# A change to a kernel

A Trainium2 kernel in Tile. Each change is traced through the code before it is run; then its result is given, and at the end why.

## The inputs

From the reference program:

~~~python
kernel_name = 'mk_seq_postln_d1_jaxref_r4_6c9aba'
~~~

The reference program's inputs, by name, type and shape:

~~~text
L0_attn_x: float32 [1, 4096, 256]
L0_attn_Wq: float32 [256, 256]
L0_attn_bq: float32 [256]
L0_attn_Wk: float32 [256, 64]
L0_attn_bk: float32 [64]
L0_attn_Wv: float32 [256, 64]
L0_attn_bv: float32 [64]
L0_attn_Wo: float32 [256, 256]
L0_attn_bo: float32 [256]
L0_ffn_W_r: float32 [256, 256]
L0_ffn_W_k: float32 [256, 256]
L0_ffn_W_v: float32 [256, 256]
L0_ffn_mu_r: float32 [256]
L0_ffn_mu_k: float32 [256]
~~~

## The kernel

This version passes the check below. Lines that stand in the diff are not repeated here, as marked.

~~~python
from collections import deque
from contextlib import ExitStack
import concourse.bass as bass
import concourse.tile as tile
from concourse import mybir
from concourse.masks import make_identity
from concourse._compat import with_exitstack
F32 = mybir.dt.float32
BF16 = mybir.dt.bfloat16
AF = mybir.ActivationFunctionType
# ... lines 11 to 24 stand in the diff
    tc: tile.TileContext,
    x,
    Wq,
    bq,
    Wk,
    bk,
    Wv,
    bv,
    Wo,
    bo,
    W_r,
    W_k,
    W_v,
    mu_r,
    mu_k,
    out,
):
    nc = tc.nc
    _, S, D = x.shape
# ... lines 44 to 63 stand in the diff
        nc.sync.dma_start(
            out=xtiles[c],
            in_=x2[c * T : (c + 1) * T, :].rearrange("(b p) d -> p b d", p=P),
        )
    load_x(0)
    def load_w(w, n, name):
        t = wload.tile([P, C2, n], F32, tag=f"w{n}", name=name)
        nc.sync.dma_start(out=t, in_=w.rearrange("(c p) n -> p c n", p=P))
        return t
    ident = const.tile([P, P], F32, tag="ident", name="ident")
# ... lines 74 to 151 stand in the diff
                nc.tensor.transpose(
# ... lines 153 to 162 stand in the diff
        ps = ps_m.tile([P, C2, 2, P], F32, tag="m", name=f"xT_ps_{c}_{b2}")
        for ch in range(C2):
            for b in range(2):
                nc.tensor.transpose(
                    ps[:, ch, b, :],
                    xtiles[c][:, 2 * b2 + b, ch * P : (ch + 1) * P],
                    ident,
                )
        nc.vector.tensor_copy(
# ... lines 172 to 310 stand in the diff
        for b in range(2):
            st = small.tile([P, 6], F32, tag="st", name=f"st_{name}_{b}")
            nc.vector.bn_stats(st, src[:, b, :])
            nc.vector.bn_aggr(mv[:, b, :], st)
        ve = small.tile([P, 2], F32, tag="ve", name=f"ve_{name}")
        nc.gpsimd.tensor_scalar(ve, mv[:, :, 1], EPS, None, ALU.add)
        rstd = small.tile([P, 2], F32, tag="rstd", name=f"rstd_{name}")
        nc.gpsimd.tensor_tensor(rstd, ve, nhalf, ALU.pow)
        for b in range(2):
            nc.vector.tensor_scalar(
                dst[:, b, :],
                src[:, b, :],
                mv[:, b, 0:1],
                rstd[:, b : b + 1],
# ... lines 325 to 366 stand in the diff
            if c == 0:
# ... lines 368 to 412 stand in the diff
        for b in range(2):
            t0 = (2 * b2 + b) * P
            for ch in range(C2):
                nc.tensor.matmul(
                    ps[:, b, :],
                    xr[c][:, ch, t0 : t0 + P],
                    wrT[:, ch, :],
# ... lines 420 to 431 stand in the diff
            t0 = (2 * b2 + b) * P
            for ch in range(C2):
                nc.tensor.matmul(
                    ps[:, b, :],
                    kact[c][:, ch, t0 : t0 + P],
                    wvT[:, ch, :],
                    start=(ch == 0),
# ... lines 439 to 445 stand in the diff
        t0 = c * T + b2 * 2 * P
# ... lines 447 to 504 stand in the diff
    "L0_attn_bq",
    "L0_attn_Wk",
    "L0_attn_bk",
    "L0_attn_Wv",
    "L0_attn_bv",
    "L0_attn_Wo",
    "L0_attn_bo",
    "L0_ffn_W_r",
    "L0_ffn_W_k",
    "L0_ffn_W_v",
    "L0_ffn_mu_r",
    "L0_ffn_mu_k",
]
def kernel(**inputs):
    import numpy as np
    import concourse.bacc as bacc
    from concourse.bass_utils import run_bass_kernel_spmd
    nc = bacc.Bacc("TRN2", target_bir_lowering=False, num_devices=1)
    arrays, args = {}, []
    for name in _INS:
        a = np.ascontiguousarray(inputs[name])
        arrays[f"in_{name}"] = a
        args.append(
            nc.dram_tensor(
                f"in_{name}", a.shape, mybir.dt.from_np(a.dtype), kind="ExternalInput"
            ).ap()
        )
    out = nc.dram_tensor("out_0", inputs["L0_attn_x"].shape, F32, kind="ExternalOutput").ap()
    with tile.TileContext(nc) as tc:
        postln_block(tc, *args, out)
    r = run_bass_kernel_spmd(nc, [arrays], core_ids=[0])
    return r.results[0]["out_0"]
~~~

## The check

Each version is built for the chip and then run in the instruction-level simulator with its race detector on. The run must end, and the outputs must be finite and agree with the reference within bounds. A version can fail by a data race, a semaphore race, a deadlock, NaN or inf, wrong values, a read of memory that it has not written, or a refusal by the build. The simulator fills memory that was never written with NaN and refuses most reads of bytes that still belong to an earlier tile. Tile gives a tile its slot at its first write; tiles of one tag take their slots in the order in which the code first writes them, while other ready work may be reordered; a deadlock over slots is found when the kernel is built.

## Change 1, to the kernel above

~~~diff
--- before.py
+++ after.py
@@ -11,14 +11,16 @@
 ALU = mybir.AluOpType
 AX = mybir.AxisListType
 PSUM = bass.MemoryType.PSUM
+PE = mybir.EngineType.PE
 P = 128
 NG = 4
 GS = 4
 DH = 16
-NH = NG * GS
+NS = 4
+Q = 32
+W = P + Q
 NEG = -(2.0**30)
 EPS = 1e-5
-Z_MIN = -87.0
 @with_exitstack
 def postln_block(
     ctx: ExitStack,
@@ -44,20 +46,21 @@
     T = 512
     NB = T // P
     NCH = S // T
+    NBLK = S // P
     C2 = D // P
     KV = NG * DH
     x2 = x.rearrange("o s d -> (o s) d")
     out2 = out.rearrange("o s d -> (o s) d")
     const = ctx.enter_context(tc.tile_pool(name="const", bufs=1))
-    wload = ctx.enter_context(tc.tile_pool(name="wload", bufs=2))
-    xin = ctx.enter_context(tc.tile_pool(name="xin", bufs=4))
+    wload = ctx.enter_context(tc.tile_pool(name="wload", bufs=3))
+    xin = ctx.enter_context(tc.tile_pool(name="xin", bufs=3))
     chunk = ctx.enter_context(tc.tile_pool(name="chunk", bufs=2))
-    pair = ctx.enter_context(tc.tile_pool(name="pair", bufs=3))
-    prob = ctx.enter_context(tc.tile_pool(name="prob", bufs=3))
+    pair = ctx.enter_context(tc.tile_pool(name="pair", bufs=2))
+    prob = ctx.enter_context(tc.tile_pool(name="prob", bufs=4))
     small = ctx.enter_context(tc.tile_pool(name="small", bufs=6))
-    ps_sc = ctx.enter_context(tc.tile_pool(name="ps_sc", bufs=2, space=PSUM))
-    ps_tr = ctx.enter_context(tc.tile_pool(name="ps_tr", bufs=2, space=PSUM))
+    ps_sc = ctx.enter_context(tc.tile_pool(name="ps_sc", bufs=3, space=PSUM))
     ps_m = ctx.enter_context(tc.tile_pool(name="ps_m", bufs=2, space=PSUM))
+    ctx.enter_context(tc.manual_schedule(engines={PE}))
     xtiles = {}
     def load_x(c):
         xtiles[c] = xin.tile([P, NB, D], F32, tag="x", name=f"x_{c}")
@@ -74,78 +77,99 @@
     make_identity(nc, ident)
     wq_l = load_w(Wq, D, "wq_l")
     wk_l = load_w(Wk, KV, "wk_l")
-    wq = const.tile([P, C2, NH, 32], F32, tag="wq", name="wq")
-    nc.vector.memset(wq, 0.0)
+    wv_l = load_w(Wv, KV, "wv_l")
+    wq = const.tile([P, C2, GS // 2, NG, 32], F32, tag="wq", name="wq")
+    wkv = const.tile([P, C2, NG, 2, DH], F32, tag="wkv", name="wkv")
     for c in range(C2):
-        nc.vector.tensor_copy(
-            wq[:, c, :, 0:DH], wq_l[:, c, :].rearrange("p (h d) -> p h d", d=DH)
-        )
-    wk = const.tile([P, C2, NG, GS, 32], F32, tag="wk", name="wk")
-    nc.vector.memset(wk, 0.0)
-    for c in range(C2):
-        for r in range(GS):
+        for rp in range(GS // 2):
             nc.vector.tensor_copy(
-                wk[:, c, :, r, 0:DH], wk_l[:, c, :].rearrange("p (g d) -> p g d", d=DH)
-            )
-    wv = const.tile([P, C2, KV], F32, tag="wv", name="wv")
-    nc.sync.dma_start(out=wv, in_=Wv.rearrange("(c p) n -> p c n", p=P))
-    bqT = const.tile([P, NG], F32, tag="bqT", name="bqT")
-    bkT = const.tile([P, NG], F32, tag="bkT", name="bkT")
-    nc.gpsimd.memset(bqT, 0.0)
-    nc.gpsimd.memset(bkT, 0.0)
+                wq[:, c, rp, :, :],
+                wq_l[:, c, :].rearrange("p (g r x) -> p r g x", g=NG, x=32)[:, rp],
+            )
+        for i, wl in enumerate((wk_l, wv_l)):
+            nc.vector.tensor_copy(
+                wkv[:, c, :, i, :], wl[:, c, :].rearrange("p (g d) -> p g d", d=DH)
+            )
+    bqT = const.tile([P, GS // 2], F32, tag="bqT", name="bqT")
+    bkT = const.tile([P, 1], F32, tag="bkT", name="bkT")
     muT = const.tile([P, 2, C2], F32, tag="muT", name="muT")
-    bv_b = const.tile([P, KV], F32, tag="bv_b", name="bv_b")
     bo_b = const.tile([P, D], F32, tag="bo_b", name="bo_b")
     with nc.allow_non_contiguous_dma(reason="small per-partition vectors, once"):
-        for r in range(GS):
+        for g in range(NG):
             nc.scalar.dma_start(
-                out=bqT[32 * r : 32 * r + DH, :],
-                in_=bq.rearrange("(g r d) -> r d g", g=NG, r=GS)[r],
-            )
-            nc.scalar.dma_start(
-                out=bkT[32 * r : 32 * r + DH, :],
-                in_=bk.rearrange("(g d) -> d g", g=NG),
-            )
+                out=bqT[32 * g : 32 * (g + 1), :],
+                in_=bq.rearrange("(g r x) -> g x r", g=NG, x=32)[g],
+            )
+            for i, bias in enumerate((bk, bv)):
+                nc.scalar.dma_start(
+                    out=bkT[32 * g + DH * i : 32 * g + DH * (i + 1), :],
+                    in_=bias.rearrange("(g d o) -> g d o", g=NG, o=1)[g],
+                )
         nc.scalar.dma_start(out=muT[:, 0, :], in_=mu_r.rearrange("(c p) -> p c", p=P))
         nc.scalar.dma_start(out=muT[:, 1, :], in_=mu_k.rearrange("(c p) -> p c", p=P))
-        nc.scalar.dma_start(out=bv_b, in_=bv.partition_broadcast(P))
         nc.scalar.dma_start(out=bo_b, in_=bo.partition_broadcast(P))
-    nmuT = const.tile([P, 2, C2], F32, tag="nmuT", name="nmuT")
-    nc.vector.tensor_scalar(nmuT, muT, -1.0, 1.0, ALU.mult, ALU.add)
-    wo = const.tile([P, C2, D], F32, tag="wo", name="wo")
-    nc.sync.dma_start(out=wo, in_=Wo.rearrange("(c p) n -> p c n", p=P))
-    ffn_l = [load_w(w, D, n) for w, n in ((W_r, "wr_l"), (W_k, "wk2_l"))]
-    ident16 = const.tile([P, P], BF16, tag="ident16", name="ident16")
-    nc.gpsimd.tensor_copy(ident16, ident)
+    bqs = const.tile([P, GS // 2], F32, tag="bqs", name="bqs")
+    nc.vector.tensor_scalar(bqs, bqT, DH**-0.5, None, ALU.mult)
+    wo = const.tile([P, 2, D], F32, tag="wo", name="wo")
+    for g in range(NG):
+        nc.sync.dma_start(
+            out=wo[32 * g : 32 * (g + 1), :, :],
+            in_=Wo[64 * g : 64 * (g + 1), :].rearrange("(rp x) n -> x rp n", x=32),
+        )
+    ffn_l = [
+        load_w(w, D, n) for w, n in ((W_r, "wr_l"), (W_k, "wk2_l"), (W_v, "wv2_l"))
+    ]
     nhalf = const.tile([P, 2], F32, tag="nhalf", name="nhalf")
     nc.gpsimd.memset(nhalf, -0.5)
-    m32 = const.tile([P, 2 * P], F32, tag="m32", name="m32")
-    nc.gpsimd.memset(m32, 0.0)
-    nc.gpsimd.affine_select(
-        out=m32,
-        in_=m32,
-        pattern=[[1, 2 * P]],
-        compare_op=ALU.is_gt,
-        fill=NEG,
-        base=0,
-        channel_multiplier=-1,
-    )
-    nc.gpsimd.affine_select(
-        out=m32,
-        in_=m32,
-        pattern=[[-1, 2 * P]],
-        compare_op=ALU.is_ge,
-        fill=NEG,
-        base=P,
-        channel_multiplier=1,
-    )
-    mask = const.tile([P, 2, 2 * P], BF16, tag="mask", name="mask")
-    mask0 = const.tile([P, 2, 2 * P], BF16, tag="mask0", name="mask0")
-    for m in (mask, mask0):
-        for b in range(2):
-            nc.gpsimd.tensor_copy(m[:, b, :], m32)
-    nc.gpsimd.memset(mask0[:, 0, 0:P], NEG)
-    def transposed_weight(wl, name):
+    a32 = const.tile([P, 2, W], F32, tag="a32", name="a32")
+    identR = const.tile([P, GS, Q], BF16, tag="identR", name="identR")
+    for r in range(GS):
+        for g in range(NG):
+            nc.vector.tensor_copy(
+                identR[32 * g : 32 * (g + 1), r, :],
+                ident[32 * g : 32 * (g + 1), 32 * g : 32 * (g + 1)],
+            )
+    maskM = const.tile([P, 2, 2, Q], BF16, tag="maskM", name="maskM")
+    mask0 = const.tile([P, NS, W], BF16, tag="mask0", name="mask0")
+    nc.gpsimd.memset(a32, 0.0)
+    for g in range(NG):
+        part = a32[32 * g : 32 * (g + 1), 0, :]
+        nc.gpsimd.affine_select(
+            out=part,
+            in_=part,
+            pattern=[[1, W]],
+            compare_op=ALU.is_gt,
+            fill=NEG,
+            base=0,
+            channel_multiplier=-1,
+        )
+        nc.gpsimd.affine_select(
+            out=part,
+            in_=part,
+            pattern=[[-1, W]],
+            compare_op=ALU.is_ge,
+            fill=NEG,
+            base=P,
+            channel_multiplier=1,
+        )
+    for u in range(2):
+        nc.vector.tensor_copy(
+            maskM[:, u, :, :],
+            a32[:, 0, :].rearrange("p (w x) -> p w x", x=Q)[:, 0:5:4, :],
+        )
+    for s in range(NS):
+        nc.vector.tensor_copy(mask0[:, s, :], a32[:, 0, :])
+        nc.vector.memset(mask0[:, s, 0 : P - Q * s], NEG)
+    kT = const.tile([P, P + S], F32, tag="kT", name="kT")
+    nc.gpsimd.memset(kT[:, 0:P], 0.0)
+    vA = const.tile([P, NBLK, NG, 32], F32, tag="vA", name="vA")
+    nc.gpsimd.memset(vA[:, :, :, DH:32], 1.0)
+    ones = const.tile([P, T], F32, tag="ones", name="ones")
+    nc.gpsimd.memset(ones, 1.0)
+    nms = [const.tile([P, 2, NG, NS], F32, tag=f"nm{i}", name=f"nm{i}") for i in range(3)]
+    for t in nms:
+        nc.gpsimd.memset(t, 0.0)
+    def transposed_weight(wl, name, scale=1.0):
         ps = ps_m.tile([P, C2, C2, P], F32, tag="m", name=f"{name}_ps")
         for o in range(C2):
             for i in range(C2):
@@ -153,10 +177,9 @@
                     ps[:, i, o, :], wl[:, o, i * P : (i + 1) * P], ident
                 )
         wt = const.tile([P, C2, D], F32, tag=name, name=name)
-        nc.scalar.copy(wt, ps.rearrange("p i o n -> p i (o n)"))
+        nc.scalar.mul(wt, ps.rearrange("p i o n -> p i (o n)"), scale)
         return wt
-    qT, kT, vA = {}, {}, {}
-    xT = {}
+    qT, xT = {}, {}
     def pre_transpose(c, b2):
         if b2 == 0:
             xT[c] = chunk.tile([P, C2, T], F32, tag="xT", name=f"xT_{c}")
@@ -172,139 +195,177 @@
             xT[c][:, :, b2 * 2 * P : (b2 + 1) * 2 * P],
             ps.rearrange("p c b n -> p c (b n)"),
         )
-    def pre_q(c, g):
-        if g == 0:
-            qT[c] = chunk.tile([P, NG, T], F32, tag="qT", name=f"qT_{c}")
-        ps = ps_m.tile([P, T], F32, tag="m", name=f"q_ps_{c}_{g}")
+    def pre_q(c, rp):
+        if rp == 0:
+            qT[c] = chunk.tile([P, NB, NS, GS, Q], F32, tag="qT", name=f"qT_{c}", bufs=3)
+        ps = ps_m.tile([P, T], F32, tag="m", name=f"q_ps_{c}_{rp}")
         for ch in range(C2):
             nc.tensor.matmul(
                 ps,
-                wq[:, ch, GS * g : GS * (g + 1), :].rearrange("p h d -> p (h d)"),
+                wq[:, ch, rp, :, :].rearrange("p g x -> p (g x)"),
                 xT[c][:, ch, :],
                 start=(ch == 0),
                 stop=(ch == C2 - 1),
             )
-        nc.vector.tensor_scalar(
-            qT[c][:, g, :], ps, bqT[:, g : g + 1], DH**-0.5, ALU.add, ALU.mult
-        )
-    def pre_k(c, g):
-        if g == 0:
-            kT[c] = chunk.tile([P, NG, P + T], F32, tag="kT", name=f"kT_{c}")
-            if c == 0:
-                nc.gpsimd.memset(kT[c][:, :, 0:P], 0.0)
-            else:
-                nc.gpsimd.tensor_copy(kT[c][:, :, 0:P], kT[c - 1][:, :, T : T + P])
-        ps = ps_m.tile([P, T], F32, tag="m", name=f"k_ps_{c}_{g}")
+        nc.scalar.activation(
+            qT[c][:, :, :, 2 * rp, :].rearrange("p b s i -> p (b s) i"),
+            ps.rearrange("p (b i) -> p b i", i=Q),
+            AF.Identity,
+            bias=bqs[:, rp : rp + 1],
+            scale=DH**-0.5,
+        )
+        for g in range(NG):
+            nc.sync.dma_start(
+                out=qT[c][32 * g : 32 * g + DH, :, :, 2 * rp + 1, :],
+                in_=qT[c][32 * g + DH : 32 * (g + 1), :, :, 2 * rp, :],
+            )
+    def pre_kv(c):
+        ps = ps_m.tile([P, T], F32, tag="m", name=f"k_ps_{c}")
         for ch in range(C2):
             nc.tensor.matmul(
                 ps,
-                wk[:, ch, g, :, :].rearrange("p h d -> p (h d)"),
+                wkv[:, ch, :, :, :].rearrange("p g i d -> p (g i d)"),
                 xT[c][:, ch, :],
                 start=(ch == 0),
                 stop=(ch == C2 - 1),
             )
         nc.scalar.activation(
-            kT[c][:, g, P : P + T], ps, AF.Identity, bias=bkT[:, g : g + 1]
+            kT[:, P + c * T : P + (c + 1) * T], ps, AF.Identity, bias=bkT[:, 0:1]
         )
     def pre_v(c):
-        vA[c] = chunk.tile([P, NB + 1, NG, DH + 1], F32, tag="vA", name=f"vA_{c}")
-        nc.gpsimd.memset(vA[c][:, 1:, :, DH : DH + 1], 1.0)
-        if c == 0:
-            nc.gpsimd.memset(vA[c][:, 0, :, :], 0.0)
-        else:
-            nc.gpsimd.tensor_copy(vA[c][:, 0, :, :], vA[c - 1][:, NB, :, :])
-        ps = ps_m.tile([P, NB, KV], F32, tag="m", name=f"v_ps_{c}")
+        ps = ps_m.tile([P, NB, NG, 2, DH], F32, tag="m", name=f"v_ps_{c}")
+        cols = slice(P + c * T, P + (c + 1) * T)
         for b in range(NB):
-            for ch in range(C2):
+            k0 = P + (c * NB + b) * P
+            nc.tensor.transpose(
+                ps[:, b, :, :, :].rearrange("p g i d -> p (g i d)"),
+                kT[:, k0 : k0 + P],
+                ident,
+            )
+        nc.vector.tensor_copy(
+            vA[:, c * NB : (c + 1) * NB, :, 0:DH], ps[:, :, :, 1, :]
+        )
+        nc.sync.dma_start(out=kT[DH : P : 32, cols], in_=ones[DH : P : 32, :])
+    def pre_tasks(c):
+        yield lambda: (pre_transpose(c, 0), pre_transpose(c, 1))
+        yield lambda: pre_kv(c)
+        for rp in range(GS // 2):
+            yield lambda rp=rp: pre_q(c, rp)
+        yield lambda: pre_v(c)
+    def maxima(b, h):
+        c, blk = divmod(b, NB)
+        sc = [
+            ps_sc.tile([P, 2, T], F32, tag="sc", name=f"sm_{b}_{h}_{i}") for i in range(2)
+        ]
+        for g in range(NG):
+            dst = sc[g // 2][:, g % 2, 0 : 2 * W]
+            g0 = 32 * g
+            if b == 0:
                 nc.tensor.matmul(
-                    ps[:, b, :],
-                    xT[c][:, ch, b * P : (b + 1) * P],
-                    wv[:, ch, :],
-                    start=(ch == 0),
-                    stop=(ch == C2 - 1),
-                )
-        for b in range(NB):
-            nc.vector.tensor_tensor(
-                vA[c][:, b + 1, :, 0:DH],
-                ps[:, b, :].rearrange("p (g d) -> p g d", d=DH),
-                bv_b.rearrange("p (g d) -> p g d", d=DH),
-                ALU.add,
-            )
-    def pre_tasks(c):
-        for b2 in range(NB // 2):
-            yield lambda b2=b2: pre_transpose(c, b2)
+                    dst,
+                    identR[g0 : g0 + 32, :, :].rearrange("p r i -> p (r i)"),
+                    mask0[g0 : g0 + 32, 2 * h : 2 * h + 2, :].rearrange("p s t -> p (s t)"),
+                    start=True,
+                    stop=False,
+                    skip_group_check=True,
+                )
+            else:
+                nc.tensor.matmul(
+                    dst.rearrange("p (u w x) -> p u w x", u=2, x=Q)[:, :, 0:5:4, :],
+                    identR[g0 : g0 + 32, :, :].rearrange("p r i -> p (r i)"),
+                    maskM[g0 : g0 + 32, :, :, :],
+                    start=True,
+                    stop=False,
+                    skip_group_check=True,
+                )
+        for u in range(2):
+            s = 2 * h + u
+            k0 = b * P + s * Q
+            for g in range(NG):
+                g0 = 32 * g
+                nc.tensor.matmul(
+                    sc[g // 2][:, g % 2, u * W : (u + 1) * W],
+                    qT[c][g0 : g0 + DH, blk, s, :, :].rearrange("p r i -> p (r i)"),
+                    kT[g0 : g0 + DH, k0 : k0 + W],
+                    start=False,
+                    stop=(u == 1),
+                    skip_group_check=True,
+                )
+        nm = nms[b % 3]
+        for i in range(2):
+            nc.vector.tensor_reduce(
+                nm[:, 0, 2 * i : 2 * i + 2, 2 * h : 2 * h + 2],
+                sc[i][:, :, 0 : 2 * W].rearrange("p g (u t) -> p g u t", u=2),
+                AX.X,
+                ALU.max,
+                negate=True,
+            )
+        if h == 1:
+            nmT = small.tile([P, Q], F32, tag="nmT", name=f"nmT_{b}")
+            nc.vector.transpose(nmT, nm.rearrange("p z g s -> p (z g s)"))
+            for r in range(GS):
+                nc.sync.dma_start(
+                    out=qT[c][DH : P : 32, blk, :, r, :],
+                    in_=nmT[32 * r : 32 * r + NG * NS, :],
+                )
+    prT = {}
+    def weights(b, role):
+        c, blk = divmod(b, NB)
+        prT[b, role] = prob.tile([P, NG, T], F32, tag="prT", name=f"prT_{b}_{role}")
+        kb = b - role
+        sc = [
+            ps_sc.tile([P, 2, T], F32, tag="sc", name=f"sw_{b}_{role}_{i}")
+            for i in range(2)
+        ]
         for g in range(NG):
-            yield lambda g=g: (pre_q(c, g), pre_k(c, g))
-        yield lambda: pre_v(c)
-    att = {}
-    def scores(c, b2, g, hp):
-        sc = ps_sc.tile([P, 2, 2, 2 * P], F32, tag="sc", name=f"sc_{c}_{b2}_{g}_{hp}")
-        m = mask0 if c == 0 and b2 == 0 else mask
-        for j in range(2):
+            g0 = 32 * g
             nc.tensor.matmul(
-                sc[:, j, :, :].rearrange("p b k -> p (b k)"),
-                ident16,
-                m.rearrange("p b k -> p (b k)"),
+                sc[g // 2][:, g % 2, :],
+                kT[g0 : g0 + DH + 1, (kb + 1) * P : (kb + 2) * P],
+                qT[c][g0 : g0 + DH + 1, blk, :, :, :].rearrange("p s r i -> p (s r i)"),
                 start=True,
-                stop=False,
-            )
-        for b in range(2):
-            q0 = (2 * b2 + b) * P
-            for j in range(2):
-                r0 = 32 * (2 * hp + j)
+                stop=True,
+            )
+        for i in range(2):
+            nc.scalar.activation(
+                prT[b, role][:, 2 * i : 2 * i + 2, :], sc[i], AF.Exp
+            )
+        sign = 1 if role == 0 else -1
+        w = prT[b, role].rearrange("p g n -> p (g n)")
+        nc.gpsimd.affine_select(
+            out=w,
+            in_=w,
+            pattern=[[0, NG], [sign * Q, NS], [0, GS], [sign, Q]],
+            compare_op=ALU.is_ge if role == 0 else ALU.is_gt,
+            fill=0.0,
+            base=0,
+            channel_multiplier=-sign,
+        )
+    attT = {}
+    def values(b):
+        av = ps_m.tile([P, T], F32, tag="m", name=f"av_{b}")
+        roles = [0] if b == 0 else [0, 1]
+        for role in roles:
+            for g in range(NG):
                 nc.tensor.matmul(
-                    sc[:, j, b, :],
-                    qT[c][r0 : r0 + DH, g, q0 : q0 + P],
-                    kT[c][r0 : r0 + DH, g, q0 : q0 + 2 * P],
-                    start=False,
-                    stop=(b == 1),
-                )
-        nmx = small.tile([P, 4], F32, tag="nmx", name=f"nmx_{c}_{b2}_{g}_{hp}")
-        nc.vector.tensor_reduce(
-            nmx, sc.rearrange("p j b k -> p (j b) k"), AX.X, ALU.max, negate=True
-        )
-        pr = prob.tile([P, 2, 2, 2 * P], F32, tag="pr", name=f"pr_{c}_{b2}_{g}_{hp}")
-        for j in range(2):
-            for b in range(2):
-                jb = 2 * j + b
-                nc.scalar.activation(
-                    pr[:, j, b, :], sc[:, j, b, :], AF.Exp, bias=nmx[:, jb : jb + 1]
-                )
-        return pr
-    def values(c, b2, g, hp, pr):
-        prT = prob.tile([P, 2, 2, 2, P], F32, tag="prT", name=f"prT_{c}_{b2}_{g}_{hp}")
-        for j in range(2):
-            tr = ps_tr.tile([P, 2, 2, P], F32, tag="tr", name=f"tr_{c}_{b2}_{g}_{hp}_{j}")
-            for b in range(2):
-                for kb in range(2):
-                    nc.tensor.transpose(
-                        tr[:, b, kb, :], pr[:, j, b, kb * P : (kb + 1) * P], ident
-                    )
-            if j == 0:
-                nc.vector.tensor_copy(prT[:, j], tr)
-            else:
-                nc.scalar.copy(prT[:, j], tr)
-        o = ps_m.tile([P, 2, 2, DH + 1], F32, tag="m", name=f"o_{c}_{b2}_{g}_{hp}")
-        for j in range(2):
-            for b in range(2):
-                for kb in range(2):
-                    nc.tensor.matmul(
-                        o[:, j, b, :],
-                        prT[:, j, b, kb, :],
-                        vA[c][:, 2 * b2 + b + kb, g, :],
-                        start=(kb == 0),
-                        stop=(kb == 1),
-                    )
-        rs = small.tile([P, 2, 2, 1], F32, tag="rs", name=f"rs_{c}_{b2}_{g}_{hp}")
-        nc.vector.reciprocal(rs, o[:, :, :, DH : DH + 1])
-        if g == 0 and hp == 0:
-            att[c, b2] = pair.tile([P, 2, NH, DH], F32, tag="att", name=f"att_{c}_{b2}")
-        h0 = GS * g + 2 * hp
+                    av[32 * g : 32 * (g + 1), :],
+                    vA[:, b - role, g, :],
+                    prT[b, role][:, g, :],
+                    start=(role == 0),
+                    stop=(role == roles[-1]),
+                )
+        oN = pair.tile([P, NS * GS, 32], F32, tag="oN", name=f"oN_{b}")
+        nc.vector.transpose(oN.rearrange("p n d -> p (n d)"), av)
+        rs = small.tile([P, NS * GS, 1], F32, tag="rs", name=f"rs_{b}")
+        nc.vector.reciprocal(rs, oN[:, :, DH : DH + 1])
+        at = pair.tile([P, NS * GS, DH], F32, tag="at", name=f"at_{b}")
         nc.vector.tensor_tensor(
-            att[c, b2][:, :, h0 : h0 + 2, :].rearrange("p b h d -> p h b d"),
-            o[:, :, :, 0:DH],
-            rs.to_broadcast([P, 2, 2, DH]),
-            ALU.mult,
+            at, oN[:, :, 0:DH], rs.to_broadcast([P, NS * GS, DH]), ALU.mult
+        )
+        attT[b] = pair.tile([P, 2, NS, Q], F32, tag="attT", name=f"attT_{b}")
+        nc.vector.transpose(
+            attT[b].rearrange("p r s i -> p s r i"),
+            at.rearrange("p (s r j) d -> p s r (j d)", s=NS, r=2),
         )
     def layernorm(dst, src, name):
         mv = small.tile([P, 2, 2], F32, tag="mv", name=f"mv_{name}")
@@ -325,42 +386,33 @@
                 ALU.subtract,
                 ALU.mult,
             )
-    def transpose_pair(dst, src, name):
-        ps = ps_m.tile([P, C2, 2, P], F32, tag="m", name=f"{name}_ps")
-        for ch in range(C2):
-            for b in range(2):
-                nc.tensor.transpose(
-                    ps[:, ch, b, :], src[:, b, ch * P : (ch + 1) * P], ident
-                )
-        nc.scalar.copy(dst, ps.rearrange("p c b n -> p c (b n)"))
-    attT, x1, x1T, kact, xr = {}, {}, {}, {}, {}
-    def a_transpose(c, b2):
-        attT[c, b2] = pair.tile([P, C2, 2 * P], F32, tag="attT", name=f"attT_{c}_{b2}")
-        transpose_pair(
-            attT[c, b2],
-            att[c, b2].rearrange("p b h d -> p b (h d)"),
-            f"attT_{c}_{b2}",
-        )
-        xs = xtiles[c][:, 2 * b2 : 2 * b2 + 2, :]
-        for b in range(2):
-            nc.gpsimd.tensor_tensor(xs[:, b, :], xs[:, b, :], bo_b, ALU.add)
-    def a_out(c, b2):
-        ps = ps_m.tile([P, 2, D], F32, tag="m", name=f"wo_ps_{c}_{b2}")
-        for b in range(2):
-            for ch in range(C2):
-                nc.tensor.matmul(
-                    ps[:, b, :],
-                    attT[c, b2][:, ch, b * P : (b + 1) * P],
-                    wo[:, ch, :],
-                    start=(ch == 0),
-                    stop=(ch == C2 - 1),
-                )
-        y = pair.tile([P, 2, D], F32, tag="y", name=f"y_{c}_{b2}")
-        nc.vector.tensor_tensor(
-            y, ps, xtiles[c][:, 2 * b2 : 2 * b2 + 2, :], ALU.add
-        )
-        x1[c, b2] = pair.tile([P, 2, D], F32, tag="x1", name=f"x1_{c}_{b2}", bufs=4)
-        layernorm(x1[c, b2], y, f"a_{c}_{b2}")
+    x1, x1T, kact, xr, wo_ps = {}, {}, {}, {}, {}
+    def a_out(b):
+        c, blk = divmod(b, NB)
+        b2, odd = divmod(blk, 2)
+        if odd == 0:
+            wo_ps[c, b2] = ps_m.tile([P, 2, D], F32, tag="m", name=f"wo_ps_{c}_{b2}")
+            xs = xtiles[c][:, blk : blk + 2, :]
+            for i in range(2):
+                nc.gpsimd.tensor_tensor(xs[:, i, :], xs[:, i, :], bo_b, ALU.add)
+        ps = wo_ps[c, b2]
+        for rp in range(2):
+            nc.tensor.matmul(
+                ps[:, odd, :],
+                attT[b][:, rp, :, :].rearrange("p s i -> p (s i)"),
+                wo[:, rp, :],
+                start=(rp == 0),
+                stop=(rp == 1),
+            )
+        if odd:
+            y = pair.tile([P, 2, D], F32, tag="y", name=f"y_{c}_{b2}")
+            nc.vector.tensor_tensor(
+                y, ps, xtiles[c][:, 2 * b2 : 2 * b2 + 2, :], ALU.add
+            )
+            x1[c, b2] = pair.tile(
+                [P, 2, D], F32, tag="x1", name=f"x1_{c}_{b2}", bufs=5
+            )
+            layernorm(x1[c, b2], y, f"a_{c}_{b2}")
     def a_x1T(c, b2):
         if b2 == 0:
             x1T[c] = chunk.tile([P, C2, T + 1], F32, tag="x1T", name=f"x1T_{c}")
@@ -368,45 +420,49 @@
                 nc.gpsimd.memset(x1T[c][:, :, 0:1], 0.0)
             else:
                 nc.gpsimd.tensor_copy(x1T[c][:, :, 0:1], x1T[c - 1][:, :, T : T + 1])
-        transpose_pair(
+        ps = ps_m.tile([P, C2, 2, P], F32, tag="m", name=f"x1T_ps_{c}_{b2}")
+        for ch in range(C2):
+            for b in range(2):
+                nc.tensor.transpose(
+                    ps[:, ch, b, :], x1[c, b2][:, b, ch * P : (ch + 1) * P], ident
+                )
+        nc.scalar.copy(
             x1T[c][:, :, 1 + b2 * 2 * P : 1 + (b2 + 1) * 2 * P],
-            x1[c, b2],
-            f"x1T_{c}_{b2}",
-        )
-    def mix(c, which):
-        xm = chunk.tile([P, C2, T], F32, tag=f"xm{which}", name=f"xm{which}_{c}")
+            ps.rearrange("p c b n -> p c (b n)"),
+        )
+    xk = {}
+    def mix(c):
+        d = chunk.tile([P, C2, T], F32, tag="xd", name=f"xd_{c}", bufs=1)
+        nc.gpsimd.tensor_tensor(
+            d, x1T[c][:, :, 1 : T + 1], x1T[c][:, :, 0:T], ALU.subtract
+        )
+        xk[c] = chunk.tile([P, C2, T], F32, tag="xk", name=f"xk_{c}", bufs=1)
+        xr[c] = chunk.tile([P, C2, T], F32, tag="xr", name=f"xr_{c}", bufs=1)
+        for which, dst in ((1, xk[c]), (0, xr[c])):
+            for ch in range(C2):
+                nc.vector.scalar_tensor_tensor(
+                    dst[:, ch, :],
+                    d[:, ch, :],
+                    muT[:, which, ch : ch + 1],
+                    x1T[c][:, ch, 0:T],
+                    ALU.mult,
+                    ALU.add,
+                )
+    def b_k(c, o):
+        if o == 0:
+            kact[c] = chunk.tile([P, C2, T], F32, tag="kact", name=f"kact_{c}", bufs=1)
+        ps = ps_m.tile([P, T], F32, tag="m", name=f"fk_ps_{c}_{o}")
         for ch in range(C2):
-            t = chunk.tile([P, T], F32, tag="mixt", name=f"mixt_{c}_{which}_{ch}")
-            nc.gpsimd.tensor_scalar(
-                t, x1T[c][:, ch, 1 : T + 1], muT[:, which, ch : ch + 1], None, ALU.mult
-            )
-            nc.vector.scalar_tensor_tensor(
-                xm[:, ch, :],
-                x1T[c][:, ch, 0:T],
-                nmuT[:, which, ch : ch + 1],
-                t,
-                ALU.mult,
-                ALU.add,
-            )
-        return xm
-    def b_k(c):
-        xk = mix(c, 1)
-        kact[c] = chunk.tile([P, C2, T], F32, tag="kact", name=f"kact_{c}")
-        for o in range(C2):
-            ps = ps_m.tile([P, T], F32, tag="m", name=f"fk_ps_{c}_{o}")
-            for ch in range(C2):
-                nc.tensor.matmul(
-                    ps,
-                    wkT[:, ch, o * P : (o + 1) * P],
-                    xk[:, ch, :],
-                    start=(ch == 0),
-                    stop=(ch == C2 - 1),
-                )
-            kr = chunk.tile([P, T], F32, tag="kr", name=f"kr_{c}_{o}")
-            nc.scalar.activation(kr, ps, AF.Relu)
-            nc.gpsimd.tensor_tensor(kact[c][:, o, :], kr, kr, ALU.mult)
-    def b_r(c):
-        xr[c] = mix(c, 0)
+            nc.tensor.matmul(
+                ps,
+                wkT[:, ch, o * P : (o + 1) * P],
+                xk[c][:, ch, :],
+                start=(ch == 0),
+                stop=(ch == C2 - 1),
+            )
+        kr = chunk.tile([P, T], F32, tag="kr", name=f"kr_{c}_{o}")
+        nc.scalar.activation(kr, ps, AF.Relu)
+        nc.gpsimd.tensor_tensor(kact[c][:, o, :], kr, kr, ALU.mult)
     sig = {}
     def c_r(c, b2):
         ps = ps_m.tile([P, 2, D], F32, tag="m", name=f"fr_ps_{c}_{b2}")
@@ -420,12 +476,8 @@
                     start=(ch == 0),
                     stop=(ch == C2 - 1),
                 )
-        e = pair.tile([P, 2, D], F32, tag="e", name=f"e_{c}_{b2}")
-        nc.vector.tensor_scalar(e, ps, Z_MIN, None, ALU.max)
-        nc.scalar.activation(e, e, AF.Exp, scale=-1.0)
-        nc.gpsimd.tensor_scalar(e, e, 1.0, None, ALU.add)
         sig[c, b2] = pair.tile([P, 2, D], F32, tag="sig", name=f"sig_{c}_{b2}")
-        nc.vector.reciprocal(sig[c, b2], e)
+        nc.scalar.activation(sig[c, b2], ps, AF.Tanh, scale=0.5)
     def c_v(c, b2):
         ps = ps_m.tile([P, 2, D], F32, tag="m", name=f"fv_ps_{c}_{b2}")
         for b in range(2):
@@ -439,7 +491,7 @@
                     stop=(ch == C2 - 1),
                 )
         y2 = pair.tile([P, 2, D], F32, tag="y2", name=f"y2_{c}_{b2}")
-        nc.vector.tensor_tensor(y2, ps, sig[c, b2], ALU.mult)
+        nc.vector.scalar_tensor_tensor(y2, sig[c, b2], 1.0, ps, ALU.add, ALU.mult)
         nc.gpsimd.tensor_tensor(y2, y2, x1[c, b2], ALU.add)
         res = pair.tile([P, 2, D], F32, tag="res", name=f"res_{c}_{b2}")
         layernorm(res, y2, f"c_{c}_{b2}")
@@ -447,58 +499,71 @@
         nc.sync.dma_start(
             out=out2[t0 : t0 + 2 * P, :].rearrange("(b p) d -> p b d", p=P), in_=res
         )
-    def post_a(c, b2):
-        yield lambda: a_transpose(c, b2)
-        yield lambda: a_out(c, b2)
-        yield lambda: a_x1T(c, b2)
-    def post_b(c):
-        yield lambda: b_k(c)
-        yield lambda: b_r(c)
-        for b2 in range(NB // 2):
-            yield lambda b2=b2: c_r(c, b2)
-            yield lambda b2=b2: c_v(c, b2)
     for task in pre_tasks(0):
         task()
     load_x(1)
+    maxima(0, 0)
     wrT = transposed_weight(ffn_l[0], "wrT")
+    maxima(0, 1)
     wkT = transposed_weight(ffn_l[1], "wkT")
-    wvT = transposed_weight(load_w(W_v, D, "wv2_l"), "wvT")
-    todo = deque()
-    def pop(n):
-        for _ in range(min(n, len(todo))):
-            todo.popleft()[1]()
-    def flush_pre(c):
-        while any(k == ("pre", c) for k, _ in todo):
-            pop(1)
-    units = [
-        (c, b2, g, hp)
-        for c in range(NCH)
-        for b2 in range(NB // 2)
-        for g in range(NG)
-        for hp in range(GS // 2)
-    ]
-    pending = None
-    for u in units + [None]:
-        if u is not None:
-            c = u[0]
-            if u[1:] == (0, 0, 0):
-                if c:
-                    flush_pre(c)
-                if c + 2 < NCH:
-                    load_x(c + 2)
-                if c + 1 < NCH:
-                    todo.extend((("pre", c + 1), t) for t in pre_tasks(c + 1))
-            pr = scores(*u)
-        if pending is not None:
-            v, vpr = pending
-            values(*v, vpr)
-            if v[2:] == (NG - 1, GS // 2 - 1):
-                todo.extend((None, t) for t in post_a(v[0], v[1]))
-                if v[1] == NB // 2 - 1:
-                    todo.extend((None, t) for t in post_b(v[0]))
-        pop(2)
-        pending = None if u is None else (u, pr)
-    pop(len(todo))
+    maxima(1, 0)
+    wvT = transposed_weight(ffn_l[2], "wvT", 0.5)
+    maxima(1, 1)
+    pre, post = deque(), deque()
+    def at(step, task):
+        post.append((step, task))
+    LEAD = 2
+    done = 0
+    b = 0
+    while b < NBLK or post:
+        m = b + LEAD
+        if m < NBLK:
+            if m % NB == 0 or b == 0:
+                c = m // NB + 1
+                if c < NCH:
+                    pre.extend(pre_tasks(c))
+        if b < NBLK:
+            c, blk = divmod(b, NB)
+            if blk == 1 and c + 2 < NCH:
+                load_x(c + 2)
+            at(b + 1, lambda b=b: values(b))
+            at(b + 2, lambda b=b: a_out(b))
+            if blk % 2:
+                at(b + 3, lambda c=c, b2=blk // 2: a_x1T(c, b2))
+            if blk == NB - 1:
+                at(b + 3, lambda c=c: mix(c))
+                for o in range(C2):
+                    at(b + 4, lambda c=c, o=o: b_k(c, o))
+                for b2 in range(2):
+                    at(b + 5 + b2, lambda c=c, b2=b2: c_r(c, b2))
+                    at(b + 5 + b2, lambda c=c, b2=b2: c_v(c, b2))
+            post = deque(sorted(post, key=lambda t: t[0]))
+        fill = []
+        while post and post[0][0] <= b:
+            fill.append(post.popleft()[1])
+        n_pre = -(-len(pre) // (NB - m % NB))
+        fill_pre = [pre.popleft() for _ in range(n_pre)]
+        tasks = []
+        while fill or fill_pre:
+            if fill:
+                tasks.append(fill.pop(0))
+            if fill_pre:
+                tasks.append(fill_pre.pop(0))
+        scores = []
+        if b < NBLK:
+            for h in range(2):
+                if m < NBLK:
+                    scores.append(lambda h=h: maxima(m, h))
+                if h == 0 or b > 0:
+                    scores.append(lambda h=h: weights(b, h))
+        n = len(tasks)
+        k = len(scores)
+        for i in range(max(k, 1)):
+            if i < k:
+                scores[i]()
+            for t in tasks[n * i // max(k, 1) : n * (i + 1) // max(k, 1)]:
+                t()
+        b += 1
 _INS = [
     "L0_attn_x",
     "L0_attn_Wq",
~~~

### Trace

1. The diff, in order.
 - Constants: `NS`, `Q=32`, `W=160` and `PE` are added; `NH` and `Z_MIN` go.
 - Pools: `wload` 3, `xin` 3, `pair` 2, `prob` 4, `ps_sc` 3; `ps_tr` goes; `manual_schedule(engines={PE})` is entered.
 - Setup: `wq` and `wkv` are repacked, with `bqT`/`bkT`/`bqs`, `wo` by group, `identR`, `maskM`, `mask0`, whole-sequence `kT` and `vA`, `ones`, and `nms`.
 - `transposed_weight` gains a scale; `pre_q`, `pre_kv` and `pre_v` are rewritten.
 - Attention: `scores` becomes `maxima` plus `weights`; `values` yields `attT`.
 - Post: `a_out` runs per block with a PSUM tile held over two calls; `mix`, `b_k`, tanh sigmoid, `c_v`.
 - Driver: step loop with `LEAD=2`.

2. PSUM space. An `sc` tile `[P,2,512]` F32 is 4 KiB, two banks; three make 6 banks. Tag `m` is one bank, twice. The sum is 8 of 8 banks, so it fits exactly.

3. Projections. `C2=2` and `D=256` follow from 16 heads of 16. The q output partition is 32g+x: x<16 is head 2rp, x>=16 is head 2rp+1. The activation writes all 128 partitions of `qT[..., 2 * rp, :]`; the DMA moves rows 32g+16..31 to rows 32g..32g+15 of slot 2rp+1. The bias is `bqs = bqT * DH**-0.5`, added after the scale, which matches the old add-then-multiply. `wkv` order (g i d) puts k at 32g+d and v at 32g+16+d; `bkT` is filled in that order by both biases, covering 128 rows.

4. Does the ones row destroy V? `kT[DH : P : 32, cols]` overwrites v's d=0 row. `pre_v` first transposes `kT[:, k0 : k0 + P]`, and the DMA is traced after, so Tile's WAR tracking holds it. `maxima` reads only `g0 : g0 + DH`; `weights` reads 17 rows, after `pre_v` in trace order.

5. Is row 16 of `qT` written for every r? For even r it holds odd-head data until the copying DMA has read it; then `out=qT[c][DH : P : 32, blk, :, r, :]` writes all four r. For odd r that is its first write. Rows 17..31 of odd r are never written, and no reader names them. The DMA has shape [4,4,32] against [16,32]: 512 elements each, in order (g,s,i) on both sides. Whether the builder wants equal shapes is not visible, so a residual doubt stays. The partition step of 32 is in dim 0, where the Trainium skill's DMA rules place partition movement.

6. Masks. Query is 128b+32s+i, and window column j is key 128b+32s+j-128. The selects keep j>i and j<=128+i, the old window. For i in 0..31 only j in 0..31 and 128..159 can be masked, which is what `0:5:4` of five 32-wide pieces picks. For b=0, `mask0[:, s, 0 : P - Q * s]` masks negative keys.

7. The `maxima` PSUM bits. For b > 0 the mask matmul with `start=True` clears the bank and writes 128 of 320 columns. The qk matmuls use `start=False`. Are columns 32..127 garbage? The Trainium skill's PSUM page says a matmul without `first_mm` overwrites where the bit is clear and adds where it is set. So middle columns are overwritten and edge columns add. All 128 output partitions are written; the reduction reads only 320 columns.

8. Row-tile collision. K is 32, 16 or 17 rows at g0=0,32,64,96: four row tiles. The same page says different row tiles may not write one bank and quadrant together. Each g targets `sc[g // 2][:, g % 2, ...]`, 512 floats, one bank of its own; u=0 and u=1 in one bank share a row tile. Slot reuse comes after the reducer's or activation's release. In `values` the four g share a bank, but as column tiles in separate quadrants; a `start` for g clears only quadrant g, so role 1 accumulates properly. Closed.

9. Softmax. `nm` [P,2,4,4] is 32 columns; `vector.transpose` works in 32x32 blocks, so nmT[32r+4g+s, i] is the negated maximum. `nms` are zeroed first, so z=1 is not NaN. The exponent covers keys outside the window too, which the later `affine_select` zeroes. Could exp overflow? It needs an excluded score more than 88 above the window's maximum. The input generator is not printed; scores scaled by 1/4 on 16 dimensions make that unlikely. Role 0 keeps key<=query, role 1 keeps key>query: together the 128-key window.

10. Values. `av[32g+d, (s r i)]`, with d=16 the sum from the ones columns of `vA`. The block transpose gives oN[32g+i, n, d]; the second gives attT[32g+16j+d, rp, s, i]. `wo[32g+x, rp]` is Wo row 64g+32rp+x, head 4g+2rp+j. These agree.

11. Slots with PE in written order. `wo_ps` opens at even `a_out` (step b+2) and closes one step later, holding one of two `m` slots. Does the other work starve? Slots come from a free pool, so every intervening `m` tile uses the other slot in turn, each drained by its own ACT or DVE reader that needs no later PE work. Only one `wo_ps` is open at a time: (0,0) spans steps 2..3, (0,1) steps 4..5. Opening the odd half clears bits, not the even half's finished data.

12. Other tags. `prT`: at step b+1 blocks b and b+1 hold 4 tiles of 4 buffers before `values(b)`. `x1`: at step 9 four live, 5 buffers. `xr`, `kact`, `xk` with one buffer: chunk 0 is written at steps 6 and 7, last read at 9; chunk 1 mixes at 10. `load_x(3)` at b=5 needs x_0, whose last read is `a_out(3)` in step 5; that chain needs no x_3, which is first used at b=6.

13. Driver counts. b=0: m=2, 5 pre tasks over two steps, 3 then 2, so qT[1] is ready before `maxima(4,0)` at b=2. At m=4..7 the counts are 2,1,1,1. When m reaches NBLK `pre` is empty. Block 0 issues only role 0, and `values(0)` uses only role 0. In the last steps k=0 and the range is 1, so all tasks run.

14. FFN. prev+mu*(x-prev) equals the old mix. (tanh(z/2)+1) times values scaled by 0.5 equals sigmoid(z)*v. The operand order matches the old `scalar_tensor_tensor`; only `ps` is in PSUM.

15. Weighing. No certain fault is found. The riskiest new access is the strided DMA into row 16 of `qT`, closed by `if h == 1` tracing it two steps before `weights` reads it. Builder acceptance of unequal DMA shapes and multi-dimensional patterns, and slot holding under fixed PE order, remain the small doubts. The forecast is a pass.

Verdict before the run: it passes the check (chance of passing: 77 in 100).

### Result

The version passed the check. It also gave the right result on a Trainium2 chip.

## Why change 1 passed

A near version deadlocked:

~~~text
DeadlockException: Deadlock detected!
Tile x_5_1417 (needed by I-1418, InstDMACopy from kernel.py::67) is waiting for a slot of tag 'x' of pool 'xin' (bufs=4); all of that tag's slots are held by x_1_257, x_2_356, x_3_524, x_4_927.
Tile fk_ps_0_1_1078 (needed by I-1079, InstMatmult from kernel.py::458) is waiting for a slot of tag 'm' of pool 'ps_m' (bufs=2); all of that tag's slots are held by q_ps_3_0_1074, wo_ps_1_0_1018.
Tile qT_3_1073 (needed by I-1077, InstActivation from kernel.py::213) is waiting for a slot of tag 'qT' of pool 'chunk' (bufs=2); all of that tag's slots are held by qT_1_423, qT_2_667.
[cut]
~~~

From that version to this one (the hunks that bear on the fault; 4 others are left out):

~~~diff
--- before.py
+++ after.py
@@ -54,5 +54,5 @@
     const = ctx.enter_context(tc.tile_pool(name="const", bufs=1))
     wload = ctx.enter_context(tc.tile_pool(name="wload", bufs=3))
-    xin = ctx.enter_context(tc.tile_pool(name="xin", bufs=4))
+    xin = ctx.enter_context(tc.tile_pool(name="xin", bufs=3))
     chunk = ctx.enter_context(tc.tile_pool(name="chunk", bufs=2))
     pair = ctx.enter_context(tc.tile_pool(name="pair", bufs=2))
@@ -199,12 +196,12 @@
             ps.rearrange("p c b n -> p c (b n)"),
         )
-    def pre_q(c, r):
-        if r == 0:
-            qT[c] = chunk.tile([P, NB, NS, GS, Q], F32, tag="qT", name=f"qT_{c}")
-        ps = ps_m.tile([P, T], F32, tag="m", name=f"q_ps_{c}_{r}")
+    def pre_q(c, rp):
+        if rp == 0:
+            qT[c] = chunk.tile([P, NB, NS, GS, Q], F32, tag="qT", name=f"qT_{c}", bufs=3)
+        ps = ps_m.tile([P, T], F32, tag="m", name=f"q_ps_{c}_{rp}")
         for ch in range(C2):
             nc.tensor.matmul(
                 ps,
-                wq[:, ch, r, :, :].rearrange("p g d -> p (g d)"),
+                wq[:, ch, rp, :, :].rearrange("p g x -> p (g x)"),
                 xT[c][:, ch, :],
                 start=(ch == 0),
@@ -212,16 +209,21 @@
             )
         nc.scalar.activation(
-            qT[c][:, :, :, r, :].rearrange("p b s i -> p (b s) i"),
+            qT[c][:, :, :, 2 * rp, :].rearrange("p b s i -> p (b s) i"),
             ps.rearrange("p (b i) -> p b i", i=Q),
             AF.Identity,
-            bias=bqs[:, r : r + 1],
+            bias=bqs[:, rp : rp + 1],
             scale=DH**-0.5,
         )
-    def pre_k(c):
+        for g in range(NG):
+            nc.sync.dma_start(
+                out=qT[c][32 * g : 32 * g + DH, :, :, 2 * rp + 1, :],
+                in_=qT[c][32 * g + DH : 32 * (g + 1), :, :, 2 * rp, :],
+            )
+    def pre_kv(c):
         ps = ps_m.tile([P, T], F32, tag="m", name=f"k_ps_{c}")
         for ch in range(C2):
             nc.tensor.matmul(
                 ps,
-                wk[:, ch, :, :].rearrange("p g d -> p (g d)"),
+                wkv[:, ch, :, :, :].rearrange("p g i d -> p (g i d)"),
                 xT[c][:, ch, :],
                 start=(ch == 0),
@@ -232,26 +234,22 @@
         )
     def pre_v(c):
-        ps = ps_m.tile([P, NB, KV], F32, tag="m", name=f"v_ps_{c}")
+        ps = ps_m.tile([P, NB, NG, 2, DH], F32, tag="m", name=f"v_ps_{c}")
+        cols = slice(P + c * T, P + (c + 1) * T)
         for b in range(NB):
-            for ch in range(C2):
-                nc.tensor.matmul(
-                    ps[:, b, :],
-                    xT[c][:, ch, b * P : (b + 1) * P],
-                    wv[:, ch, :],
-                    start=(ch == 0),
-                    stop=(ch == C2 - 1),
-                )
-        for b in range(NB):
-            nc.vector.tensor_tensor(
-                vA[:, c * NB + b, :, 0:DH],
-                ps[:, b, :].rearrange("p (g d) -> p g d", d=DH),
-                bv_b.rearrange("p (g d) -> p g d", d=DH),
-                ALU.add,
-            )
+            k0 = P + (c * NB + b) * P
+            nc.tensor.transpose(
+                ps[:, b, :, :, :].rearrange("p g i d -> p (g i d)"),
+                kT[:, k0 : k0 + P],
+                ident,
+            )
+        nc.vector.tensor_copy(
+            vA[:, c * NB : (c + 1) * NB, :, 0:DH], ps[:, :, :, 1, :]
+        )
+        nc.sync.dma_start(out=kT[DH : P : 32, cols], in_=ones[DH : P : 32, :])
     def pre_tasks(c):
         yield lambda: (pre_transpose(c, 0), pre_transpose(c, 1))
-        yield lambda: pre_k(c)
-        for r in range(GS):
-            yield lambda r=r: pre_q(c, r)
+        yield lambda: pre_kv(c)
+        for rp in range(GS // 2):
+            yield lambda rp=rp: pre_q(c, rp)
         yield lambda: pre_v(c)
     def maxima(b, h):
@@ -525,8 +523,8 @@
                 if c < NCH:
                     pre.extend(pre_tasks(c))
-                if c + 1 < NCH:
-                    load_x(c + 1)
         if b < NBLK:
             c, blk = divmod(b, NB)
+            if blk == 1 and c + 2 < NCH:
+                load_x(c + 2)
             at(b + 1, lambda b=b: values(b))
             at(b + 2, lambda b=b: a_out(b))
~~~

The place nearest to breaking is the drain of `q_ps` while PE keeps written order. At step 7, `b_k(0, 0)`, `pre_q(3, 0)` and `b_k(0, 1)` come before `a_out(5)`. `wo_ps_1_0`, opened by `a_out(4)` at step 6, still holds one of the two `m` slots, so `fk_ps_0_1` needs the slot of `q_ps_3_0`. That slot is freed only once the activation has written `qT_3`.

Here `qT` has `bufs=3`: `qT_3` takes the slot of `qT_0`, whose last PE reader is `weights(3, 1)` at step 3. The drain therefore needs no later PE work.

The near version gave `qT` two buffers. `qT_3` then needed the slot of `qT_1`, still to be read by `weights(7, 1)`, which stands later in PE order than `b_k(0, 1)`. The message shows this cycle: `fk_ps_0_1` waits on `q_ps_3_0` and `wo_ps_1_0`, and `qT_3` waits on `qT_1` and `qT_2`. The wait of `x_5` is likely a consequence: `x_1` is last read by `a_out(7)` at step 9, behind the stalled matmul.

The cut from seven projection tasks to five leaves `pre_q(3, 0)` in step 7, so the third buffer decides. The rule, written PE order plus slot release, comes from the code and the message. The third buffer alone in the near version: not run.

The trace in hindsight. Step 11 decided it, by saying each `m` tile's reader "needs no later PE work". That holds, but only because `qT` has three buffers; the trace never checked that, and step 12's list of tags leaves `qT` out. The real risk was thus only partly closed.

Step 12 is false in "at step 9 four live": at most three `x1` tiles have reads outstanding, since `c_v(0, 0)` ran at step 8 and `c_v(0, 1)` precedes `a_out(7)` in step 9. Five buffers still suffice. Step 15's "two steps before" holds only from block 2 on: `maxima(0, 1)` and `maxima(1, 1)` are traced before the loop, and `weights(0, 0)` follows in step 0; the order of the trace still covers these reads.

The result settles the doubt of step 5 over [4,4,32] against [16,32], the build's acceptance of the patterns, and slot holding under fixed PE order. Step 9 rested on an unprinted input generator; the check's inputs gave no failure.

To carry over. When an engine's order is fixed by hand and a PSUM tile stays open across steps, follow each other PSUM tile's drain to its destination tag, and check that the slot it needs was last read before the next PSUM request in that order.
